# A change to a kernel

A Trainium2 kernel in Tile for eight cores. Each change is traced through the code before it is run; then its result is given, and at the end why.

## The inputs

From the reference program:

~~~python
kernel_name = 'mk_conv_preact_d2_conv_nchw32_5022cd'
~~~

The reference program's inputs, by name, type and shape, before any split over the cores:

~~~text
x: bfloat16 [16, 32, 256, 256]
L0_conv_weight: bfloat16 [32, 32, 64, 64]
L0_conv_bias: bfloat16 [32, 1, 1]
L1_conv_weight: bfloat16 [32, 32, 3, 3]
L1_conv_gamma: bfloat16 [32]
L1_conv_beta: bfloat16 [32]
L1_conv_running_mean: bfloat16 [32]
L1_conv_running_var: bfloat16 [32]
~~~

## The kernel

This version passes the check below.

~~~python
import numpy as np
import concourse.bass as bass
from concourse import mybir
from concourse.libnrt import (
    PhysicalAddress,
    get_dma_mask_from_physical,
    logical_to_physical_core_id,
)
F16 = mybir.dt.float16
BF = mybir.dt.bfloat16
F32 = mybir.dt.float32
ACT = mybir.ActivationFunctionType
ALU = mybir.AluOpType
AX = mybir.AxisListType
G8 = [list(range(8))]
RING = 12
NCHUNK = 8
def input_shard_spec():
    return {}
def _tables():
    n = 256
    ang = 2.0 * np.pi / n
    def cos(k):
        k = np.asarray(k) % n
        q = np.round(np.cos(ang * k) * 2.0**40) / 2.0**40
        return q
    def sin(k):
        return cos(np.asarray(k) - 64)
    f = 96 + np.arange(64)
    h = np.arange(128)
    a = np.zeros((128, 2, 128))
    for t in range(2):
        a[:, t, :64] = cos(np.outer(h + 128 * t, f))
        a[:, t, 64:] = sin(np.outer(h + 128 * t, f))
    a[:, :, 96] = 1.0
    b = np.zeros((128, 2, 2, 128))
    for t in range(2):
        c, s = cos(np.outer(h + 128 * t, f)), sin(np.outer(h + 128 * t, f))
        b[:, 0, t, :64], b[:, 0, t, 64:] = c, s
        b[:, 1, t, :64], b[:, 1, t, 64:] = -s, c
    b /= 16.0
    p = np.arange(64)
    fu = 96 + 8 * ((p % 32) // 4) + 4 * (p // 32) + p % 4
    row = (np.arange(256) - 1) % 256
    d = np.stack([cos(np.outer(fu, row)), sin(np.outer(fu, row))], axis=1) / 16.0
    w = np.arange(256)
    c, s = cos(np.outer(f, w)), sin(np.outer(f, w))
    e = np.concatenate([c + s, c - s], axis=0) / 16.0
    return (x.astype(np.float16) for x in (a, b, d, e))
def kernel(tc, ins, outs):
    nc = tc.nc
    x, wt_in = ins["x"], ins["L0_conv_weight"]
    out = outs[0]
    ta, tb, td, te = _tables()
    ch = np.arange(128) % 32
    gmask = (ch[:, None] // 2 == np.arange(16)[None, :]).astype(np.float32)
    pairm = 0.5 * (np.arange(32)[:, None] // 2 == ch[None, :] // 2).astype(np.float32)
    ta_d = nc.inline_tensor(ta, name="tab_a")
    tb_d = nc.inline_tensor(tb, name="tab_b")
    td_d = nc.inline_tensor(td, name="tab_d")
    te_d = nc.inline_tensor(te, name="tab_e")
    id_d = nc.inline_tensor(np.eye(128, dtype=np.float32), name="tab_id")
    gm_d = nc.inline_tensor(gmask, name="tab_gm")
    rep_d = nc.inline_tensor((np.arange(32)[:, None] == ch[None, :]).astype(np.float16), name="tab_rep")
    pm_d = nc.inline_tensor(pairm, name="tab_pm")
    with (
        tc.sbuf_pool(name="const", bufs=1) as cp,
        tc.sbuf_pool(name="work", bufs=1) as wp,
        tc.psum_pool(name="ps", bufs=1) as pp,
    ):
        A = cp.tile([128, 2, 128], F16, name="A")
        B = cp.tile([128, 2, 2, 128], F16, name="B")
        D = cp.tile([64, 2, 256], F16, name="D")
        E = cp.tile([128, 256], F16, name="E")
        idf = cp.tile([128, 128], F32, name="idf")
        idb = cp.tile([128, 128], BF, name="idb")
        gm = cp.tile([128, 16], F32, name="gm")
        pm = cp.tile([32, 128], F32, name="pm")
        ones = cp.tile([128, 128], F32, name="ones")
        rep = cp.tile([32, 128], F16, name="rep")
        tiny = cp.tile([128, 1], F32, name="tiny")
        nc.scalar.dma_start(out=A[:], in_=ta_d[:])
        nc.scalar.dma_start(out=idf[:], in_=id_d[:])
        nc.vector.memset(ones[:], 1.0)
        nc.scalar.activation(tiny[:], ones[:, 0:1], ACT.Sqrt)
        land = [[cp.tile([128, 4, 8 * 256], BF, name=f"land{d}{h}") for h in range(2)] for d in range(2)]
        W = cp.tile([128, 32, 256], BF, name="W")
        XM = cp.tile([128, 2, 8, 2, 128], F16, name="XM")
        SA = cp.tile([128, RING, 258], BF, name="SA")
        SB = cp.tile([128, RING, 258], BF, name="SB")
        for eo in range(2):
            nc.gpsimd.memset(XM[64 * eo : 64 * eo + 32, 1], 0.0)
            nc.gpsimd.memset(XM[64 * eo + 32 : 64 * eo + 64, 0], 0.0)
        for S in (SA, SB):
            nc.gpsimd.memset(S[:, :, 0:1], 0.0)
            nc.gpsimd.memset(S[:, :, 257:258], 0.0)
        gate = [None]
        def hold(inst):
            tc.add_manual_dep(
                inst.ins, gate[0].ins.name,
                mybir.DependencyInfo(mybir.DependencyClass.Sync, mybir.DependencyReason.DATA),
                reason="loads behind the exchange",
            )
        xh_tiles = {}
        pid_s = nc.sync.partition_id()
        xb = [x[bass.ds(pid_s + 8 * b, 1)] for b in range(2)]
        prm = cp.tile([32, 5 + 288], BF, name="prm")
        def load_xh(b, k, held=False):
            t = wp.tile([128, 8, 256], BF, name="xh", tag="x4", bufs=9)
            ld = nc.sync.dma_start(
                out=t[:],
                in_=xb[b][:, 4 * k : 4 * k + 4].rearrange("o c (t p) w -> p (o c t) w", p=128),
            )
            if held:
                hold(ld)
            xh_tiles[b, k] = t
        raw = land[1][1][:].rearrange("p a (o m) -> p (a o) m", m=256)
        def load_w():
            def src(r, n):
                return wt_in[:, :, bass.ds(r, n), :].rearrange("i o u v -> i o (u v)")
            nc.sync.dma_start(out=raw[96:128], in_=src(57 - pid_s * 8, 4))
            nc.sync.dma_start(out=raw[64:96, :, 0:192], in_=src(61 - pid_s * 8, 3))
            nc.sync.dma_start(out=raw[64:96, :, 192:256], in_=src((64 - pid_s * 8) % 64, 1))
            for par in range(2):
                nc.sync.dma_start(out=W[32 * par : 32 * par + 32], in_=src(pid_s * 8 + 4 * par, 4))
        def flip_w():
            rv = raw[64:128].rearrange("p o (u v) -> p o u v", v=64)
            wv = W[64:128].rearrange("p o (u v) -> p o u v", v=64)
            nc.vector.tensor_copy(wv[:, :, :, 0], rv[:, :, ::-1, 0])
            for uu in range(4):
                nc.vector.tensor_copy(wv[:, :, uu, 1:64], rv[:, :, 3 - uu, 63:0:-1])
        def load_rows(t, b, g0, n):
            xr = xb[b].rearrange("o c (g r) w -> r (o c) g w", r=4)
            for q in range(1, 4):
                nc.sync.dma_start(out=t[32 * q : 32 * q + 32], in_=xr[q - 1][:, g0 : g0 + n])
            if g0 == 0:
                nc.sync.dma_start(out=t[0:32, 1:n], in_=xr[3][:, 0 : n - 1])
                nc.sync.dma_start(out=t[0:32, 0:1], in_=xr[3][:, 63:64])
            else:
                nc.sync.dma_start(out=t[0:32], in_=xr[3][:, g0 - 1 : g0 + n - 1])
        xa = {}
        def load_xw(b, us):
            t = wp.tile([128, 2, 256], BF, name="xw", tag="xw", bufs=2)
            load_rows(t, b, 62 if us < 0 else 0, 2)
            xa[b, us] = t
        def load_xa(b, c):
            t = wp.tile([128, 8, 256], BF, name="xa", tag="x4", bufs=9)
            load_rows(t, b, 8 * c, 8)
            xa[b, c] = t
        names = ["L0_conv_bias", "L1_conv_gamma", "L1_conv_beta", "L1_conv_running_mean", "L1_conv_running_var"]
        def load_params():
            nc.scalar.dma_start(out=gm[:], in_=gm_d[:])
            nc.scalar.dma_start(out=B[:], in_=tb_d[:])
            with nc.allow_non_contiguous_dma(reason="small parameter loads"):
                for j, nm in enumerate(names):
                    ap = ins[nm][:]
                    ap = ap.rearrange("c a b -> c (a b)") if len(ap.shape) == 3 else ap.unsqueeze(1)
                    nc.gpsimd.dma_start(out=prm[:, j : j + 1], in_=ap)
                nc.gpsimd.dma_start(
                    out=prm[:, 5:].rearrange("i (o k) -> i o k", k=9),
                    in_=ins["L1_conv_weight"].rearrange("o i a b -> i o (a b)"),
                )
            nc.gpsimd.dma_start(out=pm[:], in_=pm_d[:])
            nc.gpsimd.dma_start(out=rep[:], in_=rep_d[:])
            nc.gpsimd.dma_start(out=D[:], in_=td_d[:])
            nc.gpsimd.dma_start(out=E[:], in_=te_d[:])
        vf = cp.tile([128, 5], F32, name="vf")
        sh = cp.tile([128, 6], F32, name="sh")
        bias, gam, bet, mu, var_ = (vf[:, j : j + 1] for j in range(5))
        t0, inv, svec, nS, bs, bd = (sh[:, j : j + 1] for j in range(6))
        sg = cp.tile([128, 9, 32], F32, name="sg")
        ws = cp.tile([128, 9, 32], F16, name="ws")
        LW = cp.tile([128, 6, 3, 32], F16, name="LW")
        def prep_params():
            v = nc.vector
            nc.gpsimd.memset(LW[:], 0.0)
            v.tensor_copy(idb[:], idf[:])
            pps = pp.tile([128, 293], F32, name="pps", tag="g", bufs=1)
            nc.tensor.matmul(pps[:], rep[:], prm[:], start=True, stop=True)
            v.tensor_copy(vf[:], pps[:, 0:5])
            v.tensor_scalar(
                sg[:], pps[:, 5:].rearrange("p (o k) -> p k o", k=9), 0.0, 2.0, ALU.is_ge, ALU.mult
            )
            v.tensor_scalar(t0, var_, 1e-5, None, ALU.add)
            nc.scalar.activation(t0, t0, ACT.Sqrt)
            v.reciprocal(t0, t0)
            v.tensor_tensor(inv, t0, gam, ALU.mult)
            v.tensor_tensor(t0, mu, inv, ALU.mult)
            v.tensor_tensor(svec, bet, t0, ALU.subtract)
            v.tensor_scalar(nS, svec, -1.0, 0.0, ALU.mult, ALU.add)
            v.tensor_tensor(bs, bias, svec, ALU.add)
            dg = cp.tile([32, 32], F32, name="dg")
            v.tensor_scalar(dg[:], idf[0:32, 0:32], sh[0:32, 1:2], None, ALU.mult)
            ips = pp.tile([128, 33], F32, name="ips", tag="g", bufs=1)
            nc.tensor.matmul(ips[:, 0:32], ones[0:32, :], dg[:], start=True, stop=True)
            nc.tensor.matmul(ips[:, 32:33], pm[:], vf[0:32, 0:1], start=True, stop=True)
            v.tensor_tensor(bd, bias, ips[:, 32:33], ALU.subtract)
            v.scalar_tensor_tensor(
                ws[:], sg[:], -1.0, ips[:, 0:32].unsqueeze(1).to_broadcast([128, 9, 32]), ALU.add, ALU.mult
            )
        def prep_weights():
            taps = [
                {3: 0, 0: 1, 1: 2},
                {0: 0, 1: 1, 2: 2},
                {1: 0, 2: 1, 3: 2},
                {2: 0, 3: 1, 0: 2},
                {1: 1, 2: 2},
                {3: 0, 0: 1},
            ]
            for v, m in enumerate(taps):
                for q, kh in m.items():
                    nc.vector.tensor_copy(
                        LW[32 * q : 32 * q + 32, v], ws[32 * q : 32 * q + 32, 3 * kh : 3 * kh + 3]
                    )
        Tt, Pt, sts = {}, {}, {}
        SQ = {0: "dadpddadpdadpdad", 1: "p" * 16}
        def stage1(b, g):
            if g == 0:
                Tt[b] = wp.tile([128, 2, 128, 32], F16, name="T", tag="T", bufs=1)
                Pt[b] = wp.tile([128, 2, 16], F32, name="P", tag="P", bufs=2)
            T, P = Tt[b], Pt[b]
            xt = xh_tiles[b, g // 2]
            sq = SQ[b][g]
            tps = pp.tile([128, 2, 2, 128], F32, name="tps", tag="a", bufs=3)
            blks = [
                (im, w, t, xt[:, 2 * (2 * (g % 2) + im) + t, 128 * w : 128 * w + 128])
                for im in range(2) for w in range(2) for t in range(2)
            ]
            for im, w, t, blk in blks:
                nc.tensor.matmul(tps[:, im, w, :], blk, A[:, t, :], start=t == 0, stop=t == 1)
            if sq == "p":
                gram = pp.tile([128, 128], F32, name="gram", tag="g", bufs=1)
                for n, (_, _, _, blk) in enumerate(blks):
                    nc.tensor.matmul(gram[:], blk, blk, start=n == 0, stop=n == 7)
            if sq == "p":
                junk = wp.tile([128, 128], F32, name="junk", tag="junk", bufs=1)
            else:
                junk = wp.tile([128, 1024], BF, name="junk", tag="x1s", bufs=3)
            xs = xt[:, 4 * (g % 2) : 4 * (g % 2) + 4, :].rearrange("p a w -> p (a w)")
            acc = P[:, 1, g : g + 1]
            nc.scalar.activation(
                T[:, :, :, 2 * g : 2 * g + 2].rearrange("p w u i -> p i w u"),
                tps[:], ACT.Copy, scale=1.0 / 16.0,
            )
            if sq == "a":
                nc.scalar.activation(junk[:], xs, ACT.Square, accum_out=acc)
            if sq == "d":
                nc.vector.scalar_tensor_tensor(junk[:], xs, 1.0, xs, ALU.mult, ALU.mult, accum_out=acc)
            nc.vector.tensor_reduce(P[:, 0, g : g + 1], tps[:, :, :, 96], AX.XY, ALU.add)
            if sq == "p":
                nc.vector.scalar_tensor_tensor(
                    junk[:], gram[:], 1.0, idf[:], ALU.mult, ALU.mult, accum_out=acc
                )
        def stats(b):
            P = Pt[b]
            junk = wp.tile([128, 128], F32, name="junk", tag="junk", bufs=1)
            jf = junk[:, 0:16]
            sps = pp.tile([128, 2, 16], F32, name="sps", tag="g", bufs=1)
            nc.tensor.matmul(
                sps[:].rearrange("p a g -> p (a g)"), ones[:], P[:].rearrange("p a g -> p (a g)"),
                start=True, stop=True,
            )
            st = wp.tile([128, 6], F32, name="st", tag="st", bufs=2)
            for s in range(2):
                nc.vector.scalar_tensor_tensor(
                    jf, sps[:, s, :], 1.0 / 131072.0, gm[:], ALU.mult, ALU.mult, accum_out=st[:, s : s + 1]
                )
            nc.vector.tensor_tensor(st[:, 2:3], st[:, 0:1], st[:, 0:1], ALU.mult)
            nc.vector.tensor_tensor(st[:, 3:4], st[:, 1:2], st[:, 2:3], ALU.subtract)
            nc.vector.tensor_scalar(st[:, 3:4], st[:, 3:4], 0.0, 1e-5, ALU.max, ALU.add)
            nc.scalar.activation(st[:, 4:5], st[:, 3:4], ACT.Sqrt)
            nc.vector.reciprocal(st[:, 4:5], st[:, 4:5])
            sts[b] = st
        def sign_bias(b):
            st = sts[b]
            nc.vector.tensor_tensor(st[:, 5:6], bd, st[:, 0:1], ALU.subtract)
        def stage2(b):
            T = Tt[b]
            Fq = wp.tile([128, 8, 2, 2, 64], F16, name="Fq", tag="FM", bufs=1)
            def part(t):
                fps = pp.tile([128, 2, 2, 128], F32, name="fps", tag="a", bufs=3)
                for s2 in range(2):
                    for j in range(2):
                        us = [8 * (2 * t + s2) + 2 * cg + j for cg in range(4)]
                        terms = [(0, 0), (0, 1), (1, 0), (1, 1)]
                        for n, (cs, w) in enumerate(terms):
                            for cg in range(4):
                                u = us[cg]
                                last = 1 if u == 32 else 3
                                if n > last:
                                    continue
                                nc.tensor.matmul(
                                    fps[32 * cg : 32 * cg + 32, s2, j, :],
                                    T[:, w, 64 * cs + u, :], B[:, cs, w, :],
                                    start=n == 0, stop=n == last,
                                    tile_position=(0, 32 * cg),
                                )
                return fps
            def evac(t, fps):
                rstd = sts[b][:, 4:5]
                for s2 in range(2):
                    o = Fq[:, 2 * t + s2].rearrange("p e j v -> p j e v")
                    i = fps[:, s2].rearrange("p j (e v) -> p j e v", v=64)
                    if s2:
                        gate[0] = nc.scalar.activation(o, i, ACT.Identity, scale=rstd)
                    else:
                        nc.vector.tensor_scalar(o, i, rstd, None, ALU.mult)
            fps0 = part(0)
            stats(b)
            fps1 = part(1)
            evac(0, fps0)
            fps2 = part(2)
            evac(1, fps1)
            fps3 = part(3)
            evac(2, fps2)
            evac(3, fps3)
            return Fq
        def a2a_in(cc, Fq):
            n = 0
            for par in range(2):
                for eo in range(2):
                    p0 = 64 * eo + 32 * par
                    n += cc.remote_dma_broadcast_einops(
                        XM[p0 : p0 + 32, par],
                        Fq[64 * par : 64 * par + 64, :, eo].rearrange("p s j v -> p s (j v)"),
                        remote_sem=cc.sems[0], rearrange="R (c i) S m -> S i R c m", sizes={"c": 2},
                    )
            return n
        def mix(b):
            M = wp.tile([128, 4, 16, 32], F16, name="M", tag="FM", bufs=1)
            XMv = XM[:].rearrange("p a r c m -> p (a r) c m")
            for k in range(4):
                mps = pp.tile([128, 16, 32], F32, name="mps", tag="a", bufs=3)
                nc.vector.memset(mps[:], 0.0)
                for v4 in range(16):
                    for vq in range(4):
                        v = 16 * vq + v4
                        nc.tensor.matmul(
                            mps[32 * vq : 32 * vq + 16, v4, :],
                            XMv[:, :, k // 2, 64 * (k % 2) + v], W[:, :, 64 * k + v],
                            start=True, stop=True, tile_position=(0, 32 * vq),
                        )
                if k % 2:
                    gate[0] = nc.scalar.activation(M[:, k], mps[:], ACT.Copy)
                else:
                    nc.vector.tensor_copy(M[:, k], mps[:])
            return M
        def a2a_out(cc, M, Tin):
            n = 0
            for vq in range(4):
                for par in range(2):
                    p0 = 32 * vq + 8 * par
                    n += cc.remote_dma_broadcast_einops(
                        Tin[32 * par : 32 * par + 32, vq, :],
                        M[p0 : p0 + 8].rearrange("p k o v -> p k (o v)"),
                        remote_sem=cc.sems[0], rearrange="R S k m -> S (R k) m",
                    )
            return n
        def inverse1(b, Tin):
            G = wp.tile([128, 256, 32], F16, name="G", tag="T" if b else "G", bufs=1)
            Tv = wp.tile([64, 32, 64], F16, name="Tv", tag="FM", bufs=1)
            for vq in range(4):
                o = Tv[:, :, 16 * vq : 16 * vq + 16].rearrange("p o v -> p v o")
                i = Tin[:, vq].rearrange("p (v o) -> p v o", o=32)
                if vq % 2:
                    nc.scalar.activation(o, i, ACT.Copy)
                else:
                    nc.vector.tensor_copy(o, i)
            for o2 in range(16):
                gps = pp.tile([128, 2, 256], F32, name="gps", tag="a", bufs=3)
                for oi in range(2):
                    o = 2 * o2 + oi
                    lhsT = Tv[:, o, :]
                    for cs in range(2):
                        nc.tensor.matmul(
                            gps[64 * cs : 64 * cs + 64, oi, :], lhsT, D[:, cs, :],
                            start=True, stop=True, tile_position=(0, 64 * cs),
                        )
                dst = G[:, :, 2 * o2 : 2 * o2 + 2].rearrange("p h c -> p c h")
                if o2 % 2:
                    nc.scalar.activation(dst, gps[:], ACT.Copy)
                else:
                    nc.vector.tensor_copy(dst, gps[:])
            return G
        x1s_t = {}
        def sign_unit(b, us, st, G):
            pos = 2 * (us + 1) % RING
            ur = us % 32
            if us < 0:
                xt = xa[b, -1][:]
            elif us == 32:
                xt = xa[b, 32][:]
            else:
                xt = xa[b, us // 4][:, 2 * (us % 4) : 2 * (us % 4) + 2, :]
            xps = pp.tile([128, 2, 256], F32, name="xps", tag="x", bufs=2)
            nc.tensor.matmul(xps[:], idb[:], xt, start=True, stop=False, skip_group_check=True)
            for s in range(2):
                g = 2 * ur + s
                nc.tensor.matmul(
                    xps[:, s, :], G[:, 4 * g : 4 * g + 4, :].rearrange("p h c -> p (h c)"), E[:],
                    start=False, stop=True, skip_group_check=True,
                )
            nc.scalar.activation(SA[:, pos : pos + 2, 1:257], xps[:], ACT.Sign, bias=st[:, 5:6])
            if 0 <= us < 32:
                x1s = wp.tile([128, 2, 256], F32, name="x1s", tag="x1s", bufs=3)
                nc.scalar.activation(x1s[:], xps[:], ACT.Identity, bias=bs)
                x1s_t[b, us] = x1s
            nc.vector.tensor_copy(SB[64:128, pos : pos + 2, 1:257], SA[64:128, pos : pos + 2, 1:257])
            if pos == 0:
                nc.vector.tensor_copy(SB[0:64, RING - 1, 1:257], SA[0:64, 0, 1:257])
                nc.vector.tensor_copy(SB[0:64, 0, 1:257], SA[0:64, 1, 1:257])
            else:
                nc.vector.tensor_copy(SB[0:64, pos - 1 : pos + 1, 1:257], SA[0:64, pos : pos + 2, 1:257])
        def conv_unit(b, u, ost):
            pos = 2 * (u + 1) % RING
            prv = (pos - 1) % RING
            cps = pp.tile([128, 2, 256], F32, name="cps", tag="c", bufs=2)
            def mm(qo, var, kw, rhs, dst, start, stop):
                nc.tensor.matmul(
                    dst, LW[:, var, kw, :], rhs, start=start, stop=stop, tile_position=(0, 32 * qo),
                )
            jobs = []
            for qo in range(4):
                o = cps[32 * qo : 32 * qo + 32]
                if qo in (1, 2):
                    parts = [(qo, SA, pos, 2, o)]
                    if qo == 1 and u == 0:
                        parts = [(4, SA, pos, 1, o[:, 0:1]), (1, SA, pos + 1, 1, o[:, 1:2])]
                elif qo == 3:
                    parts = [(3, SB, pos, 2, o)]
                else:
                    if u == 0:
                        parts = [(5, SB, prv, 1, o[:, 0:1]), (0, SB, pos, 1, o[:, 1:2])]
                    elif pos == 0:
                        parts = [(0, SB, prv, 1, o[:, 0:1]), (0, SB, pos, 1, o[:, 1:2])]
                    else:
                        parts = [(0, SB, prv, 2, o)]
                seq = []
                for var, S, p0, n, dst in parts:
                    for kw in range(3):
                        seq.append((qo, var, kw, S[:, p0 : p0 + n, kw : kw + 256], dst, kw == 0, kw == 2))
                jobs.append(seq)
            for i in range(max(map(len, jobs))):
                for seq in jobs:
                    if i < len(seq):
                        mm(*seq[i])
            so = 2 * (u % 4)
            nc.vector.scalar_tensor_tensor(
                ost[:, so : so + 2, :], cps[:], nS, x1s_t.pop((b, u))[:], ALU.max, ALU.add
            )
        def store(src, r0, n, b, c, q):
            orow = out[8 * b + r0 : 8 * b + r0 + n].rearrange("b c (g r) w -> r (b c) g w", r=4)
            src = src.rearrange("p (g w) -> p g w", w=256)
            g0 = 8 * c
            if q:
                nc.sync.dma_start(out=orow[q - 1][:, g0 : g0 + 8], in_=src)
            elif c == 0:
                nc.sync.dma_start(out=orow[3][:, 0:7], in_=src[:, 1:8])
                nc.sync.dma_start(out=orow[3][:, 63:64], in_=src[:, 0:1])
            else:
                nc.sync.dma_start(out=orow[3][:, g0 - 1 : g0 + 7], in_=src)
        ARRIVE = [(1, 2, 3), (4, 5, 6, 7)]
        def ship(b, c, ost):
            k = NCHUNK * b + c
            L = land[k % 2]
            flat = ost[:].rearrange("p g w -> p (g w)")
            def own():
                for q in range(4):
                    store(flat[32 * q : 32 * q + 32], 0, 1, b, c, q)
            if k == 0:
                with tc.If(pid_s < 1):
                    own()
            with tc.collective(
                replica_groups=G8, shared_outs=[t[:] for t in L], sems=2, alternate_barrier_sems=True
            ) as cc:
                for arm in tc.SwitchCoreId([mybir.EngineType.Pool], n=128):
                    rank = arm.logical % 8
                    base = arm.logical - rank
                    phys = [logical_to_physical_core_id(base + r, arm.node_id_4) for r in range(8)]
                    root = PhysicalAddress.from_phys(phys[0], node_id=arm.node_id_4)
                    masks = [get_dma_mask_from_physical(phys[r], phys[0]) for r in range(8)]
                    if rank:
                        p0 = 32 * (rank % 4)
                        for q in range(4):
                            cc.remote_dma(
                                L[rank // 4][p0 : p0 + 32, q, :], flat[32 * q : 32 * q + 32],
                                remote_sem=cc.sems[rank // 4], pid=root.pnc, routing_id=root.rid,
                                dma_engine_mask=masks[rank],
                            )
                    else:
                        cc.wait_entry_barrier(synchronizes=[t[:] for t in L])
                        for h, grp in enumerate(ARRIVE):
                            cc.wait_inc(
                                cc.sems[h], 4 * sum(bin(masks[r]).count("1") for r in grp), acquire=[L[h][:]]
                            )
            for h, grp in enumerate(ARRIVE):
                with tc.If(pid_s < 1):
                    p0 = 32 * (grp[0] % 4)
                    for q in range(4):
                        store(L[h][p0:, q, :], grp[0], len(grp), b, c, q)
                    if h and k:
                        own()
        Gs = {}
        def exchange_in(b, between=None):
            with tc.collective(replica_groups=G8, shared_outs=[XM[:]], sems=1) as cc:
                Fq = stage2(b)
                n = a2a_in(cc, Fq)
                if between:
                    between()
                cc.wait_inc(cc.sems[0], n, acquire=[XM[:]])
        def exchange_out(b, between=None):
            Tin = wp.tile([64, 4, 512], F16, name="Tin", tag="Tin", bufs=1)
            with tc.collective(replica_groups=G8, shared_outs=[Tin[:]], sems=1) as cc:
                M = mix(b)
                n = a2a_out(cc, M, Tin)
                if between:
                    between()
                cc.wait_inc(cc.sems[0], n, acquire=[Tin[:]])
            return Tin
        with tc.manual_schedule():
            LATER = {
                (0, 0): [lambda: load_xa(0, 6)],
                (0, 1): [lambda: load_xa(0, 7), lambda: load_xw(0, 32)],
                (0, 2): [lambda: load_xw(1, -1), lambda: load_xa(1, 0)],
                (1, 2): [lambda: load_xw(1, 32)],
            }
            for c in range(1, 8):
                LATER[(c + 2) // 8, (c + 2) % 8] = [lambda c=c: load_xa(1, c)] + LATER.get(
                    ((c + 2) // 8, (c + 2) % 8), []
                )
            load_params()
            for k in range(8):
                load_xh(0, k)
            load_w()
            load_xh(1, 0)
            for g in range(16):
                stage1(0, g)
            exchange_in(0)
            for k in range(1, 7):
                load_xh(1, k, k == 1)
            flip_w()
            for g in range(6):
                stage1(1, g)
            Tin = exchange_out(0)
            load_xh(1, 7, True)
            load_xw(0, -1)
            for c in range(6):
                load_xa(0, c)
            prep_params()
            sign_bias(0)
            prep_weights()
            for g in range(6, 10):
                stage1(1, g)
            Gs[0] = inverse1(0, Tin)
            for b in range(2):
                for us in range(-1, 2):
                    sign_unit(b, us, sts[b], Gs[b])
                for c in range(NCHUNK):
                    ost = wp.tile([128, 8, 256], BF, name="ost", tag="ost", bufs=3)
                    for j in range(4):
                        u = 4 * c + j
                        if u + 2 <= 32:
                            sign_unit(b, u + 2, sts[b], Gs[b])
                        conv_unit(b, u, ost)
                        if b == 0 and 4 <= u < 10:
                            stage1(1, 6 + u)
                    if b == 0:
                        if c == 2:
                            exchange_in(1)
                            sign_bias(1)
                        if c == 3:
                            Tin = exchange_out(1)
                        if c == 4:
                            Gs[1] = inverse1(1, Tin)
                    ship(b, c, ost)
                    for fn in LATER.get((b, c), ()):
                        fn()
~~~

## The check

Each version is built for the chip and then run in the instruction-level simulator with its race detector on. The run must end, and the outputs must be finite and agree with the reference within bounds. A version can fail by a data race, a semaphore race, a deadlock, NaN or inf, wrong values, a read of memory that it has not written, or a refusal by the build. The simulator fills memory that was never written with NaN and refuses most reads of bytes that still belong to an earlier tile. Tile gives a tile its slot at its first write; tiles of one tag take their slots in the order in which the code first writes them, while other ready work may be reordered; a deadlock over slots is found when the kernel is built. The race detector takes semaphore waits and drains, with what follows from them, as order. Queue order serves between TensorE's matmuls and transposes, except in the row-tile case below; on another engine it does not order a compute instruction's write after an earlier compute instruction's read, whatever the distance. It also counts as data races, when nothing orders them, two engines on one PSUM bank and 32-partition quadrant, reads included; two matmuls from different row tiles of one tiling mode into one bank and quadrant; and two Pool instructions in which different Q7 cores both read or both write the same 16 partitions, the cores being counted from each operand's start partition. A wait on an engine's compute instruction covers its earlier compute instructions. Most reads of SBUF or PSUM bytes last written under another tensor's name are refused, padding included.

## Change 1, to the kernel above

~~~diff
--- before.py
+++ after.py
@@ -95,9 +95,11 @@
             nc.gpsimd.memset(S[:, :, 0:1], 0.0)
             nc.gpsimd.memset(S[:, :, 257:258], 0.0)
         gate = [None]
+        def set_gate():
+            gate[0] = nc.cur_bb.bb.instructions[-1].name
         def hold(inst):
             tc.add_manual_dep(
-                inst.ins, gate[0].ins.name,
+                inst.ins, gate[0],
                 mybir.DependencyInfo(mybir.DependencyClass.Sync, mybir.DependencyReason.DATA),
                 reason="loads behind the exchange",
             )
@@ -213,44 +215,50 @@
                         LW[32 * q : 32 * q + 32, v], ws[32 * q : 32 * q + 32, 3 * kh : 3 * kh + 3]
                     )
         Tt, Pt, sts = {}, {}, {}
-        SQ = {0: "dadpddadpdadpdad", 1: "p" * 16}
-        def stage1(b, g):
-            if g == 0:
+        SQ = {0: ["ad", "pd", "ad", "pd", "ad", "ad", "pd", "ad"], 1: ["pp"] * 8}
+        SQ[0][7] = "pd"
+        def stage1(b, k):
+            if k == 0:
                 Tt[b] = wp.tile([128, 2, 128, 32], F16, name="T", tag="T", bufs=1)
                 Pt[b] = wp.tile([128, 2, 16], F32, name="P", tag="P", bufs=2)
             T, P = Tt[b], Pt[b]
-            xt = xh_tiles[b, g // 2]
-            sq = SQ[b][g]
-            tps = pp.tile([128, 2, 2, 128], F32, name="tps", tag="a", bufs=3)
-            blks = [
-                (im, w, t, xt[:, 2 * (2 * (g % 2) + im) + t, 128 * w : 128 * w + 128])
-                for im in range(2) for w in range(2) for t in range(2)
-            ]
-            for im, w, t, blk in blks:
-                nc.tensor.matmul(tps[:, im, w, :], blk, A[:, t, :], start=t == 0, stop=t == 1)
-            if sq == "p":
-                gram = pp.tile([128, 128], F32, name="gram", tag="g", bufs=1)
-                for n, (_, _, _, blk) in enumerate(blks):
-                    nc.tensor.matmul(gram[:], blk, blk, start=n == 0, stop=n == 7)
-            if sq == "p":
-                junk = wp.tile([128, 128], F32, name="junk", tag="junk", bufs=1)
-            else:
-                junk = wp.tile([128, 1024], BF, name="junk", tag="x1s", bufs=3)
-            xs = xt[:, 4 * (g % 2) : 4 * (g % 2) + 4, :].rearrange("p a w -> p (a w)")
-            acc = P[:, 1, g : g + 1]
-            nc.scalar.activation(
-                T[:, :, :, 2 * g : 2 * g + 2].rearrange("p w u i -> p i w u"),
-                tps[:], ACT.Copy, scale=1.0 / 16.0,
-            )
-            if sq == "a":
-                nc.scalar.activation(junk[:], xs, ACT.Square, accum_out=acc)
-            if sq == "d":
-                nc.vector.scalar_tensor_tensor(junk[:], xs, 1.0, xs, ALU.mult, ALU.mult, accum_out=acc)
-            nc.vector.tensor_reduce(P[:, 0, g : g + 1], tps[:, :, :, 96], AX.XY, ALU.add)
-            if sq == "p":
-                nc.vector.scalar_tensor_tensor(
-                    junk[:], gram[:], 1.0, idf[:], ALU.mult, ALU.mult, accum_out=acc
+            xt = xh_tiles[b, k]
+            tp, gr = [], {}
+            for e, sq in enumerate(SQ[b][k]):
+                g = 2 * k + e
+                if sq == "d":
+                    junk = wp.tile([128, 1024], BF, name="junk", tag="x1s", bufs=3)
+                    xs = xt[:, 4 * e : 4 * e + 4, :].rearrange("p a w -> p (a w)")
+                    nc.vector.scalar_tensor_tensor(
+                        junk[:], xs, 1.0, xs, ALU.mult, ALU.mult, accum_out=P[:, 1, g : g + 1]
+                    )
+            for e, sq in enumerate(SQ[b][k]):
+                g = 2 * k + e
+                tps = pp.tile([128, 2, 2, 128], F32, name="tps", tag="a", bufs=3)
+                blks = [
+                    (im, w, t, xt[:, 2 * (2 * e + im) + t, 128 * w : 128 * w + 128])
+                    for im in range(2) for w in range(2) for t in range(2)
+                ]
+                for im, w, t, blk in blks:
+                    nc.tensor.matmul(tps[:, im, w, :], blk, A[:, t, :], start=t == 0, stop=t == 1)
+                if sq == "p":
+                    gram = pp.tile([128, 128], F32, name="gram", tag="g", bufs=1)
+                    for n, (_, _, _, blk) in enumerate(blks):
+                        nc.tensor.matmul(gram[:], blk, blk, start=n == 0, stop=n == 7)
+                nc.scalar.activation(
+                    T[:, :, :, 2 * g : 2 * g + 2].rearrange("p w u i -> p i w u"),
+                    tps[:], ACT.Copy, scale=1.0 / 16.0,
                 )
+                if sq == "a":
+                    junk = wp.tile([128, 1024], BF, name="junk", tag="x1s", bufs=3)
+                    xs = xt[:, 4 * e : 4 * e + 4, :].rearrange("p a w -> p (a w)")
+                    nc.scalar.activation(junk[:], xs, ACT.Square, accum_out=P[:, 1, g : g + 1])
+                if sq == "p":
+                    junk = wp.tile([128, 128], F32, name="junk", tag="junk", bufs=1)
+                    nc.vector.scalar_tensor_tensor(
+                        junk[:], gram[:], 1.0, idf[:], ALU.mult, ALU.mult, accum_out=P[:, 1, g : g + 1]
+                    )
+                nc.vector.tensor_reduce(P[:, 0, g : g + 1], tps[:, :, :, 96], AX.XY, ALU.add)
         def stats(b):
             P = Pt[b]
             junk = wp.tile([128, 128], F32, name="junk", tag="junk", bufs=1)
@@ -302,7 +310,7 @@
                     o = Fq[:, 2 * t + s2].rearrange("p e j v -> p j e v")
                     i = fps[:, s2].rearrange("p j (e v) -> p j e v", v=64)
                     if s2:
-                        gate[0] = nc.scalar.activation(o, i, ACT.Identity, scale=rstd)
+                        nc.scalar.activation(o, i, ACT.Identity, scale=rstd)
                     else:
                         nc.vector.tensor_scalar(o, i, rstd, None, ALU.mult)
             fps0 = part(0)
@@ -331,7 +339,6 @@
             XMv = XM[:].rearrange("p a r c m -> p (a r) c m")
             for k in range(4):
                 mps = pp.tile([128, 16, 32], F32, name="mps", tag="a", bufs=3)
-                nc.vector.memset(mps[:], 0.0)
                 for v4 in range(16):
                     for vq in range(4):
                         v = 16 * vq + v4
@@ -341,20 +348,18 @@
                             start=True, stop=True, tile_position=(0, 32 * vq),
                         )
                 if k % 2:
-                    gate[0] = nc.scalar.activation(M[:, k], mps[:], ACT.Copy)
+                    nc.scalar.activation(M[:, k], mps[:], ACT.Copy)
                 else:
                     nc.vector.tensor_copy(M[:, k], mps[:])
             return M
         def a2a_out(cc, M, Tin):
             n = 0
             for vq in range(4):
-                for par in range(2):
-                    p0 = 32 * vq + 8 * par
-                    n += cc.remote_dma_broadcast_einops(
-                        Tin[32 * par : 32 * par + 32, vq, :],
-                        M[p0 : p0 + 8].rearrange("p k o v -> p k (o v)"),
-                        remote_sem=cc.sems[0], rearrange="R S k m -> S (R k) m",
-                    )
+                n += cc.remote_dma_broadcast_einops(
+                    Tin[:, vq, :],
+                    M[32 * vq : 32 * vq + 16].rearrange("p k v o -> p k (v o)"),
+                    remote_sem=cc.sems[0], rearrange="R (p S) k m -> S (p R k) m", sizes={"p": 2, "k": 4},
+                )
             return n
         def inverse1(b, Tin):
             G = wp.tile([128, 256, 32], F16, name="G", tag="T" if b else "G", bufs=1)
@@ -460,9 +465,17 @@
             else:
                 nc.sync.dma_start(out=orow[3][:, g0 - 1 : g0 + 7], in_=src)
         ARRIVE = [(1, 2, 3), (4, 5, 6, 7)]
+        def arms():
+            for arm in tc.SwitchCoreId([mybir.EngineType.Pool], n=128):
+                rank = arm.logical % 8
+                base = arm.logical - rank
+                phys = [logical_to_physical_core_id(base + r, arm.node_id_4) for r in range(8)]
+                root = PhysicalAddress.from_phys(phys[0], node_id=arm.node_id_4)
+                yield rank, root, [get_dma_mask_from_physical(phys[r], phys[0]) for r in range(8)]
+        def opened(L):
+            return tc.collective(replica_groups=G8, shared_outs=[L[:]], sems=1, alternate_barrier_sems=True)
         def ship(b, c, ost):
             k = NCHUNK * b + c
-            L = land[k % 2]
             flat = ost[:].rearrange("p g w -> p (g w)")
             def own():
                 for q in range(4):
@@ -470,34 +483,31 @@
             if k == 0:
                 with tc.If(pid_s < 1):
                     own()
-            with tc.collective(
-                replica_groups=G8, shared_outs=[t[:] for t in L], sems=2, alternate_barrier_sems=True
-            ) as cc:
-                for arm in tc.SwitchCoreId([mybir.EngineType.Pool], n=128):
-                    rank = arm.logical % 8
-                    base = arm.logical - rank
-                    phys = [logical_to_physical_core_id(base + r, arm.node_id_4) for r in range(8)]
-                    root = PhysicalAddress.from_phys(phys[0], node_id=arm.node_id_4)
-                    masks = [get_dma_mask_from_physical(phys[r], phys[0]) for r in range(8)]
-                    if rank:
-                        p0 = 32 * (rank % 4)
-                        for q in range(4):
-                            cc.remote_dma(
-                                L[rank // 4][p0 : p0 + 32, q, :], flat[32 * q : 32 * q + 32],
-                                remote_sem=cc.sems[rank // 4], pid=root.pnc, routing_id=root.rid,
-                                dma_engine_mask=masks[rank],
-                            )
-                    else:
-                        cc.wait_entry_barrier(synchronizes=[t[:] for t in L])
-                        for h, grp in enumerate(ARRIVE):
+            for h, grp in enumerate(ARRIVE):
+                L = land[k % 2][h]
+                with opened(L) as cc:
+                    for rank, root, masks in arms():
+                        if rank in grp:
+                            p0 = 32 * (rank % 4)
+                            for q in range(4):
+                                cc.remote_dma(
+                                    L[p0 : p0 + 32, q, :], flat[32 * q : 32 * q + 32],
+                                    remote_sem=cc.sems[0], pid=root.pnc, routing_id=root.rid,
+                                    dma_engine_mask=masks[rank],
+                                )
+                        elif rank:
+                            cc.wait_entry_barrier(synchronizes=[])
+                        else:
+                            cc.wait_entry_barrier(synchronizes=[L[:]])
                             cc.wait_inc(
-                                cc.sems[h], 4 * sum(bin(masks[r]).count("1") for r in grp), acquire=[L[h][:]]
+                                cc.sems[0], 4 * sum(bin(masks[r]).count("1") for r in grp), acquire=[L[:]]
                             )
             for h, grp in enumerate(ARRIVE):
+                L = land[k % 2][h]
                 with tc.If(pid_s < 1):
                     p0 = 32 * (grp[0] % 4)
                     for q in range(4):
-                        store(L[h][p0:, q, :], grp[0], len(grp), b, c, q)
+                        store(L[p0:, q, :], grp[0], len(grp), b, c, q)
                     if h and k:
                         own()
         Gs = {}
@@ -505,6 +515,7 @@
             with tc.collective(replica_groups=G8, shared_outs=[XM[:]], sems=1) as cc:
                 Fq = stage2(b)
                 n = a2a_in(cc, Fq)
+                set_gate()
                 if between:
                     between()
                 cc.wait_inc(cc.sems[0], n, acquire=[XM[:]])
@@ -513,45 +524,57 @@
             with tc.collective(replica_groups=G8, shared_outs=[Tin[:]], sems=1) as cc:
                 M = mix(b)
                 n = a2a_out(cc, M, Tin)
+                set_gate()
                 if between:
                     between()
                 cc.wait_inc(cc.sems[0], n, acquire=[Tin[:]])
             return Tin
+        later = {}
+        def at(b, c, *fns):
+            later.setdefault((b, c), []).extend(fns)
+        def fwd(k):
+            return lambda: stage1(1, k)
         with tc.manual_schedule():
-            LATER = {
-                (0, 0): [lambda: load_xa(0, 6)],
-                (0, 1): [lambda: load_xa(0, 7), lambda: load_xw(0, 32)],
-                (0, 2): [lambda: load_xw(1, -1), lambda: load_xa(1, 0)],
-                (1, 2): [lambda: load_xw(1, 32)],
-            }
-            for c in range(1, 8):
-                LATER[(c + 2) // 8, (c + 2) % 8] = [lambda c=c: load_xa(1, c)] + LATER.get(
-                    ((c + 2) // 8, (c + 2) % 8), []
-                )
             load_params()
             for k in range(8):
                 load_xh(0, k)
             load_w()
             load_xh(1, 0)
-            for g in range(16):
-                stage1(0, g)
+            for k in range(8):
+                stage1(0, k)
             exchange_in(0)
             for k in range(1, 7):
                 load_xh(1, k, k == 1)
             flip_w()
-            for g in range(6):
-                stage1(1, g)
+            for k in range(2):
+                stage1(1, k)
             Tin = exchange_out(0)
             load_xh(1, 7, True)
             load_xw(0, -1)
-            for c in range(6):
+            for c in range(5):
                 load_xa(0, c)
             prep_params()
             sign_bias(0)
             prep_weights()
-            for g in range(6, 10):
-                stage1(1, g)
+            for k in range(2, 4):
+                stage1(1, k)
             Gs[0] = inverse1(0, Tin)
+            def inv_b1():
+                Gs[1] = inverse1(1, Tins[1])
+            def ex_out():
+                Tins[1] = exchange_out(1)
+            Tins = {}
+            at(0, 3, lambda: exchange_in(1), lambda: sign_bias(1))
+            at(0, 4, ex_out)
+            at(0, 5, inv_b1)
+            extra = {5: 4, 7: 5, 9: 6, 11: 7}
+            at(0, 0, lambda: load_xa(0, 5))
+            at(0, 1, lambda: load_xa(0, 6))
+            at(0, 2, lambda: load_xa(0, 7), lambda: load_xw(0, 32))
+            at(0, 3, lambda: load_xw(1, -1), lambda: load_xa(1, 0))
+            for c in range(1, 8):
+                at((c + 3) // 8, (c + 3) % 8, lambda c=c: load_xa(1, c))
+            at(1, 2, lambda: load_xw(1, 32))
             for b in range(2):
                 for us in range(-1, 2):
                     sign_unit(b, us, sts[b], Gs[b])
@@ -562,16 +585,8 @@
                         if u + 2 <= 32:
                             sign_unit(b, u + 2, sts[b], Gs[b])
                         conv_unit(b, u, ost)
-                        if b == 0 and 4 <= u < 10:
-                            stage1(1, 6 + u)
-                    if b == 0:
-                        if c == 2:
-                            exchange_in(1)
-                            sign_bias(1)
-                        if c == 3:
-                            Tin = exchange_out(1)
-                        if c == 4:
-                            Gs[1] = inverse1(1, Tin)
+                        if b == 0 and u in extra:
+                            stage1(1, extra[u])
                     ship(b, c, ost)
-                    for fn in LATER.get((b, c), ()):
+                    for fn in later.get((b, c), ()):
                         fn()
~~~

### Trace

**Step 1. The hunks in order.**
- `set_gate`/`hold`: the gate becomes the name of the last instruction in the current block.
- `stage1(b, k)`: handles a whole xh tile (two g). It touches tags "a", "g", "x1s", "junk", "T", "P", and hoists the "d" squares.
- `evac`: no longer sets the gate.
- `mix`: drops `nc.vector.memset(mps[:], 0.0)` and the gate.
- `a2a_out`: one broadcast per vq, over 16 partitions of M and 64 of Tin.
- `arms`, `opened`, `ship`: one collective with one semaphore per landing half, where there was one collective with two.
- `exchange_in`/`exchange_out`: call `set_gate()`.
- Schedule: `later` and `at`, five xa loads up front, the b=1 exchange one chunk later, stage1 at u = 5, 7, 9, 11.

**Step 2. The gate.** `load_xh(1, k, k == 1)` and `load_xh(1, 7, True)` use it, each after an exchange has set it. Could the held load be needed by the gated instruction? The gate lies inside exchange 0, which uses T(0), XM, W and M; none comes from xh(1, 1) or xh(1, 7). No cycle follows. What `nc.cur_bb.bb.instructions[-1]` names inside a collective is not printed.

**Step 3. stage1, coverage.** k = 0, "ad": e=1 writes `P[:, 1, 1:2]` on VectorE, then e=0 takes `tps`, copies to T columns 0:2, and "a" writes `P[:, 1, 0:1]`. k = 3, "pd": g = 6 and 7. k = 7, "pd" after the override: g = 14 and 15. For b = 1, "pp" gives both columns through gram. P rows 0 and 1 are therefore full for all 16 g, and T columns 2g:2g+2 run from 0 to 31. The xt index is `2*(2*e+im)+t`, 0 to 7, inside the tile's 8.

**Step 4. stage1, slots.** PSUM tags total 3 + 1 + 2 + 2 = 8 banks, unchanged. Could gram with bufs=1 block with "pp"? The VectorE read of gram(e=0) is issued before gram(e=1) is written, and depends on that gram and the junk slot. At most one hoisted junk exists per call in x1s (3 slots), and its only accessor is its own instruction. No slot cycle appears.

**Step 5. x4 slots.** First writes 1 to 9: xh(0,0..7), xh(1,0). Writes 10 to 15, xh(1,1..6), follow stage1(0), which releases eight. Write 16 is xh(1,7). After stage1(1,0..1), xh(1,2..7) occupy 6, so xa(0,0..2) fit. xa(0,3) and xa(0,4) sit on the SP queue until stage1(1,2) and stage1(1,3), which need no later SP load. Then xh(1,4..7) and five xa make 9. xa(0,5), at the end of c=0, takes xa(0,0)'s slot, since `sign_unit` has reached us = 5. xa(0,6) follows stage1(1,4) and stage1(1,5). xa(0,5) is first wanted at us = 20, in c = 4, long after its load. This closes.

**Step 6. T, FM and the late exchange.** stage1(1,7) runs at u=11, the last unit of c=2. `exchange_in(1)` comes after ship in c=3, so T(1) is complete. G(1), tag "T", is written in c=5, after stage2(1) has read T(1). Fq, M and Tv follow one another in FM. `Tins = {}` is set before either lambda runs. `sign_bias(1)` precedes b=1.

**Step 7. mix without the memset.** `XMv[:, :, k // 2, 64 * (k % 2) + v]` has shape [128, 16], because `(a r)` is 2·8. The stationary operand therefore has 16 columns and the output has 16 partitions: `mps[32 * vq : 32 * vq + 16, v4, :]`. For k=0, v4=0, vq=0 it writes partitions 0–15, columns 0–31. A middle trip, v4=7, vq=2, writes partitions 64–79. The last, v4=15, vq=3, writes 96–111. After 64 matmuls the written partitions are 0–15, 32–47, 64–79 and 96–111. Nothing writes 16–31, 48–63, 80–95 or 112–127 of mps.

**Step 8. Who reads the gap?** `a2a_out` takes only `M[32 * vq : 32 * vq + 16]`, so nothing sent uses it. The evacuations, however, are `nc.vector.tensor_copy(M[:, k], mps[:])` for k = 0, 2 and `nc.scalar.activation(M[:, k], mps[:], ACT.Copy)` for k = 1, 3. Both read all 128 partitions, and no line narrows them. Could the matmul count as writing its whole quadrant? The Trainium skill's PSUM page says the has_written bit is set on the inactive partitions of a written quadrant while the data stays untouched, so the data is still old.

**Step 9. What those bytes hold.** mps has tag "a", with 3 slots. In exchange 0, fps tiles filled those slots on all partitions (`fps[32 * cg : 32 * cg + 32, ...]`), and tps of stage1(1,0..1) followed with 128-partition outputs. So the first read, `mix(0)` with k=0, reads partitions 16–31 last written under tps or fps. The check refuses bytes of an earlier tile. The values would be finite and never shipped, so neither NaN nor a wrong value comes first. The old memset was the only writer of that gap, and this is certain on every schedule.

**Step 10. a2a_out.** M's slice is [16, 4, 512]; `(p S)` with p=2 gives S=8, and `(p R k)` = 2·8·4 = 64, which matches Tin's 64 partitions. The old form put par at 32·par with (R k) beneath it: the same order. Shapes agree.

**Step 11. ship.** For h=0, ranks 1–3 send 4 copies each, and rank 0 waits for 4·Σ bits of masks 1–3. For h=1, ranks 4–7 do the same. Idle ranks call `wait_entry_barrier(synchronizes=[])`. Row p0 is 32·(rank % 4), matching `L[p0:]` in store with 3 and 4 ranks. Barrier semaphore handling with `alternate_barrier_sems` is not printed; in any case the first ship comes after `mix(0)`.

**Step 12. Weighing.** Steps 7 to 9 give a certain fault, at the first evacuation of `exchange_out(0)`, before any ship. The unprinted collective and block internals are only possible faults. The forecast is a refused read of PSUM bytes in mps that this tile never wrote.

Verdict before the run: it reads memory that it has not written, or goes out of bounds (chance of passing: 4 in 100).

### Result

The version read memory that it had not written, or went out of bounds.

~~~text
concourse.bass_interp.WorkerFailure: Worker process crashed during simulation: 1 (exit code 1), 2 (exit code 1), 3 (exit code 1), 4 (exit code 1), 5 (exit code 1), 6 (exit code 1), 7 (exit code 1), 8 (exit code 1)
Worker 1 raised RuntimeError: Attempt to read data for psum tensor mps_822 (id: 34) accessed memory that's potentially conflicting with
- tps_752 (line 237, id: 28)
(The other workers' errors are in this exception's `raised`, and on stderr.)
~~~

## Trying a fix

Steps 7 to 9 found this: worker 1's mps_822 is the reading PSUM tensor, and tps_752 (line 237, id 28) names the tile whose old bytes lie in its gap. The cure must write that gap before the full-width evacuations; the deleted memset alone did so.

~~~diff
--- before.py
+++ after.py
@@ -340,4 +340,5 @@
             for k in range(4):
                 mps = pp.tile([128, 16, 32], F32, name="mps", tag="a", bufs=3)
+                nc.vector.memset(mps[:], 0.0)
                 for v4 in range(16):
                     for vq in range(4):
~~~

The memset writes all 128 partitions of each mps, so both evacuations read only bytes of that tile; the matmuls still overwrite their 16 partitions per quadrant. It adds no tile or slot, and the passing kernel had it at the same place. What may still show is a fault that the first one hid: the merged send in a2a_out, the gate taken from the current block, or the barriers of the 32 collectives in ship. Chance of passing: 77 in 100.

The patched version passed the check.

The run confirms that the uncovered partitions were the fault and that no second one stood behind it in this check; the patched version was not run on a chip. The patch cures the read by really writing the bytes, but gives up the change's removal of the memset and makes each tile's matmuls wait for VectorE again. "The cure must write that gap" is too strong: evacuating only `mps[32 * vq : 32 * vq + 16]` into the same rows of M is another place to mend, untested.

## Why change 1 failed

The deciding rule is the check's refusal of bytes last written under another tensor's name. Before the change, the memset gave every partition of each `mps` to that tile ahead of the matmuls.

No result depends on those bytes, since `a2a_out` sends only 16 rows of M per vq. By the code, a chip would copy stale values into rows that nobody sends; no chip run was made.

The trace in hindsight. Steps 7 to 9 decided it, and they hold: the 16-partition output, the 128-partition read and the missing memset.

Of the two names that step 9 allowed, the message gives `tps`. stage1(1, 0) and stage1(1, 1) put four `tps` tiles through the three slots of tag "a" before `mix(0)`, so `tps` is the likely name in each.

Step 2 rested on the unprinted meaning of `nc.cur_bb.bb.instructions[-1]`, and step 11 on unprinted barrier handling. The patched version keeps both, along with the regrouped `stage1`, the x4 order and the merged `a2a_out` broadcast, so the check accepts them together. That settles nothing about a chip.

To carry over. When a memset of a tile is removed, compare the bytes that its other writers cover with those that its readers take; here, a 16-column stationary operand leaves half of each 32-partition quadrant unwritten.
